# Block hand-off between the copying engine and the DMA store in the adjacency build phase

A Trainium2 kernel in raw Bass, reviewed for correctness before it was run.

## The reference

~~~python
import numpy as np
import jax
import jax.numpy as jnp
def _softmax(x, axis=-1):
    return jax.nn.softmax(x, axis=axis)
def _gelu(x):
    return jax.nn.gelu(x, approximate=True)
def _silu(x):
    return jax.nn.silu(x)
def _sigmoid(x):
    return jax.nn.sigmoid(x)
def _layernorm(x, axis=-1, eps=1e-05):
    m = jnp.mean(x, axis=axis, keepdims=True)
    v = jnp.var(x, axis=axis, keepdims=True)
    return (x - m) / jnp.sqrt(v + eps)
def _scatter_add(tgt, idx, src, axis=0):
    return tgt.at[idx].add(src)
def _segment_sum(src, seg, n):
    return jax.ops.segment_sum(src, seg, n)
kernel_name = 'mk_gnn_ffn_d2_gnn_r32_72069a'
def setup_inputs(seed: int=0):
    np.random.seed(seed)
    _w = jnp.asarray
    def _rec_inputs():
        import jax
        import jax.numpy as jnp
        _gk = jax.random.key(seed)
        x = -0.0003713 + 1 * jax.random.normal(jax.random.fold_in(_gk, 1), (3125, 256), jnp.float32)
        src = jax.random.randint(jax.random.fold_in(_gk, 2), (50000,), 0, 3125, jnp.int32)
        dst = jnp.minimum((3125 * jax.random.uniform(jax.random.fold_in(_gk, 3), (50000,)) ** 2.0).astype(jnp.int32), 99999)
        _o = jnp.argsort(dst, stable=True)
        src = src[_o]
        dst = dst[_o]
        return (x, src, dst)
    x, src, dst = _rec_inputs()
    def _L0_gnn_setup():
        import jax, jax.numpy as jnp
        import numpy as np
        N = 50000
        E = 25000
        IN, HID, OUT = (256, 512, 256)
        key = jax.random.key(seed)
        ks = jax.random.split(key, 8)
        x = jax.random.normal(ks[0], (N, IN), dtype=jnp.float32)
        edge_index = jax.random.randint(ks[1], (2, E), 0, N, dtype=jnp.int64)
        def lin(k, fan_out, fan_in):
            s = 1.0 / np.sqrt(fan_in)
            return jax.random.uniform(k, (fan_out, fan_in), jnp.float32, -s, s)
        return {'x': x, 'edge_index': edge_index, 'W1l': lin(ks[2], HID, IN), 'b1': jnp.zeros((HID,), jnp.float32), 'W1r': lin(ks[3], HID, IN), 'W2l': lin(ks[4], OUT, HID), 'b2': jnp.zeros((OUT,), jnp.float32), 'W2r': lin(ks[5], OUT, HID)}
    _L0_gnn_all = _L0_gnn_setup()
    _L0_gnn_in = {k: v for k, v in _L0_gnn_all.items() if k in ('W1l', 'b1', 'W1r', 'W2l', 'b2', 'W2r')}
    del _L0_gnn_all
    def _L0_ffn_setup():
        import jax, jax.numpy as jnp
        import numpy as np
        B, S, D, E, H, K = (4, 128, 256, 8, 512, 2)
        key = jax.random.key(seed)
        ks = jax.random.split(key, 6)
        x = jax.random.normal(ks[0], (B, S, D), jnp.float32)
        Wg = jax.random.normal(ks[1], (D, E), jnp.float32) * 0.02
        bg = jnp.zeros((E,), jnp.float32)
        W1 = jax.random.normal(ks[2], (E, D, H), jnp.float32) * 0.02
        b1 = jnp.zeros((E, H), jnp.float32)
        W2 = jax.random.normal(ks[3], (E, H, D), jnp.float32) * 0.02
        b2 = jnp.zeros((E, D), jnp.float32)
        return {'x': x, 'Wg': Wg, 'bg': bg, 'W1': W1, 'b1': b1, 'W2': W2, 'b2': b2}
    _L0_ffn_all = _L0_ffn_setup()
    _L0_ffn_in = {k: v for k, v in _L0_ffn_all.items() if k in ('Wg', 'bg', 'W1', 'b1', 'W2', 'b2')}
    del _L0_ffn_all
    def _L1_gnn_setup():
        import jax, jax.numpy as jnp
        import numpy as np
        N_NODES = 50000
        N_EDGES = 25000
        D = 256
        N_LAYERS = 2
        def _gcn_conv(x, W, b, src, dst, n):
            h = x @ W
            loops = jnp.arange(n, dtype=src.dtype)
            s = jnp.concatenate([src, loops])
            d = jnp.concatenate([dst, loops])
            deg = jax.ops.segment_sum(jnp.ones(s.shape[0], dtype=x.dtype), d, num_segments=n)
            dinv = jnp.where(deg > 0, deg ** (-0.5), 0.0)
            norm = dinv[s] * dinv[d]
            msg = h[s] * norm[:, None]
            return jax.ops.segment_sum(msg, d, num_segments=n) + b
        key = jax.random.key(seed)
        k1, k2, k3, k4, k5, k6 = jax.random.split(key, 6)
        inp = {}
        inp['input'] = jax.random.normal(k1, (N_NODES, D), dtype=jnp.float32)
        inp['edge_index'] = jax.random.randint(k2, (2, N_EDGES), 0, N_NODES, dtype=jnp.int64)
        scale = 1.0 / np.sqrt(D)
        inp['weight'] = jax.random.normal(k3, (D, D), dtype=jnp.float32) * scale
        inp['bias'] = jnp.zeros((D,), dtype=jnp.float32)
        inp['conv_w'] = jax.random.normal(k4, (N_LAYERS, D, D), dtype=jnp.float32) * scale
        inp['conv_b'] = jnp.zeros((N_LAYERS, D), dtype=jnp.float32)
        return inp
    _L1_gnn_all = _L1_gnn_setup()
    _L1_gnn_in = {k: v for k, v in _L1_gnn_all.items() if k in ('weight', 'bias', 'conv_w', 'conv_b')}
    del _L1_gnn_all
    def _L1_ffn_setup():
        import jax, jax.numpy as jnp
        import numpy as np
        B, T, D, H, E = (16, 128, 256, 512, 8)
        key = jax.random.key(seed)
        ks = jax.random.split(key, 5)
        x = jax.random.normal(ks[0], (B, T, D), dtype=jnp.float32)
        gate_w = jax.random.normal(ks[1], (D, E), dtype=jnp.float32) * 0.02
        gate_b = jnp.zeros((E,), dtype=jnp.float32)
        W1 = jax.random.normal(ks[2], (E, D, H), dtype=jnp.float32) * 0.02
        b1 = jnp.zeros((E, H), dtype=jnp.float32)
        W2 = jax.random.normal(ks[3], (E, H, D), dtype=jnp.float32) * 0.02
        b2 = jnp.zeros((E, D), dtype=jnp.float32)
        return {'x': x, 'gate_w': gate_w, 'gate_b': gate_b, 'W1': W1, 'b1': b1, 'W2': W2, 'b2': b2}
    _L1_ffn_all = _L1_ffn_setup()
    _L1_ffn_in = {k: v for k, v in _L1_ffn_all.items() if k in ('gate_w', 'gate_b', 'W1', 'b1', 'W2', 'b2')}
    del _L1_ffn_all
    return {'x': x, 'src': src, 'dst': dst, 'L0_gnn_W1l': _L0_gnn_in['W1l'], 'L0_gnn_b1': _L0_gnn_in['b1'], 'L0_gnn_W1r': _L0_gnn_in['W1r'], 'L0_gnn_W2l': _L0_gnn_in['W2l'], 'L0_gnn_b2': _L0_gnn_in['b2'], 'L0_gnn_W2r': _L0_gnn_in['W2r'], 'L0_ffn_Wg': _L0_ffn_in['Wg'], 'L0_ffn_bg': _L0_ffn_in['bg'], 'L0_ffn_W1': _L0_ffn_in['W1'], 'L0_ffn_b1': _L0_ffn_in['b1'], 'L0_ffn_W2': _L0_ffn_in['W2'], 'L0_ffn_b2': _L0_ffn_in['b2'], 'L1_gnn_weight': _L1_gnn_in['weight'], 'L1_gnn_bias': _L1_gnn_in['bias'], 'L1_gnn_conv_w': _L1_gnn_in['conv_w'], 'L1_gnn_conv_b': _L1_gnn_in['conv_b'], 'L1_ffn_gate_w': _L1_ffn_in['gate_w'], 'L1_ffn_gate_b': _L1_ffn_in['gate_b'], 'L1_ffn_W1': _L1_ffn_in['W1'], 'L1_ffn_b1': _L1_ffn_in['b1'], 'L1_ffn_W2': _L1_ffn_in['W2'], 'L1_ffn_b2': _L1_ffn_in['b2']}
def reference(x, src, dst, L0_gnn_W1l, L0_gnn_b1, L0_gnn_W1r, L0_gnn_W2l, L0_gnn_b2, L0_gnn_W2r, L0_ffn_Wg, L0_ffn_bg, L0_ffn_W1, L0_ffn_b1, L0_ffn_W2, L0_ffn_b2, L1_gnn_weight, L1_gnn_bias, L1_gnn_conv_w, L1_gnn_conv_b, L1_ffn_gate_w, L1_ffn_gate_b, L1_ffn_W1, L1_ffn_b1, L1_ffn_W2, L1_ffn_b2):
    import jax
    import jax.numpy as jnp
    def _L0_gnn_ref(x, edge_index, W1l, b1, W1r, W2l, b2, W2r):
        import jax, jax.numpy as jnp
        import numpy as np
        N = 50000
        E = 25000
        IN, HID, OUT = (256, 512, 256)
        src, dst = (edge_index[0], edge_index[1])
        n = x.shape[0]
        deg = jax.ops.segment_sum(jnp.ones((src.shape[0],), x.dtype), dst, num_segments=n)
        inv_deg = 1.0 / jnp.maximum(deg, 1.0)
        def sage(h, Wl, b, Wr):
            agg = jax.ops.segment_sum(h[src], dst, num_segments=n) * inv_deg[:, None]
            return agg @ Wl.T + b + h @ Wr.T
        h = jax.nn.relu(sage(x, W1l, b1, W1r))
        z = sage(h, W2l, b2, W2r)
        return z
    def _L0_ffn_ref(x, Wg, bg, W1, b1, W2, b2):
        import jax, jax.numpy as jnp
        import numpy as np
        B, S, D, E, H, K = (4, 128, 256, 8, 512, 2)
        Bv, Sv, Dv = x.shape
        gate_scores = x @ Wg + bg
        _, idx = jax.lax.top_k(gate_scores, K)
        mask = jax.nn.one_hot(idx, E, dtype=x.dtype).sum(axis=-2)
        xf = x.reshape(-1, Dv)
        mf = mask.reshape(-1, E)
        h = jax.nn.gelu(jnp.einsum('td,edh->teh', xf, W1) + b1[None], approximate=False)
        y = jnp.einsum('teh,ehd->ted', h, W2) + b2[None]
        out = jnp.einsum('ted,te->td', y, mf)
        return out.reshape(Bv, Sv, Dv)
    def _L1_gnn_ref(input, edge_index, weight, bias, conv_w, conv_b):
        import jax, jax.numpy as jnp
        import numpy as np
        N_NODES = 50000
        N_EDGES = 25000
        D = 256
        N_LAYERS = 2
        def _gcn_conv(x, W, b, src, dst, n):
            h = x @ W
            loops = jnp.arange(n, dtype=src.dtype)
            s = jnp.concatenate([src, loops])
            d = jnp.concatenate([dst, loops])
            deg = jax.ops.segment_sum(jnp.ones(s.shape[0], dtype=x.dtype), d, num_segments=n)
            dinv = jnp.where(deg > 0, deg ** (-0.5), 0.0)
            norm = dinv[s] * dinv[d]
            msg = h[s] * norm[:, None]
            return jax.ops.segment_sum(msg, d, num_segments=n) + b
        n = input.shape[0]
        src, dst = (edge_index[0], edge_index[1])
        x = jax.nn.relu(input @ weight + bias)
        for i in range(conv_w.shape[0]):
            x = jax.nn.relu(_gcn_conv(x, conv_w[i], conv_b[i], src, dst, n))
        return x
    def _L1_ffn_ref(x, gate_w, gate_b, W1, b1, W2, b2):
        import jax, jax.numpy as jnp
        import numpy as np
        B, T, D, H, E = (16, 128, 256, 512, 8)
        Bb, Tt, Dd = x.shape
        Ee = gate_w.shape[1]
        xf = x.reshape(-1, Dd)
        N = xf.shape[0]
        logits = xf @ gate_w + gate_b
        probs = jax.nn.softmax(logits, axis=-1)
        top2_vals, top2_idx = jax.lax.top_k(probs, 2)
        cw = jnp.zeros((N, Ee), dtype=xf.dtype).at[jnp.arange(N)[:, None], top2_idx].add(top2_vals)
        def step(acc, params):
            w1, bb1, w2, bb2, we = params
            h = jax.nn.gelu(xf @ w1 + bb1, approximate=False)
            y = h @ w2 + bb2
            return (acc + we[:, None] * y, None)
        out, _ = jax.lax.scan(step, jnp.zeros_like(xf), (W1, b1, W2, b2, cw.T))
        return out.reshape(Bb, Tt, Dd)
    edge_index = jnp.stack([src, dst])
    x = x + _L0_gnn_ref(_layernorm(x, axis=-1), edge_index, L0_gnn_W1l, L0_gnn_b1, L0_gnn_W1r, L0_gnn_W2l, L0_gnn_b2, L0_gnn_W2r)
    x = x + _L0_ffn_ref(_layernorm(x, axis=-1)[None], L0_ffn_Wg, L0_ffn_bg, L0_ffn_W1, L0_ffn_b1, L0_ffn_W2, L0_ffn_b2)[0]
    x = x + _L1_gnn_ref(_layernorm(x, axis=-1), edge_index, L1_gnn_weight, L1_gnn_bias, L1_gnn_conv_w, L1_gnn_conv_b)
    x = x + _L1_ffn_ref(_layernorm(x, axis=-1)[None], L1_ffn_gate_w, L1_ffn_gate_b, L1_ffn_W1, L1_ffn_b1, L1_ffn_W2, L1_ffn_b2)[0]
    return x
_drawn_inputs = setup_inputs
def setup_inputs(seed=0):
    import zlib
    import numpy as np
    out = dict(_drawn_inputs(seed))
    spreads = {'L0_gnn_b1': (0.0, 0.1),
     'L0_gnn_b2': (0.0, 0.1),
     'L0_ffn_bg': (0.0, 0.1),
     'L0_ffn_b1': (0.0, 0.1),
     'L0_ffn_b2': (0.0, 0.1),
     'L1_gnn_bias': (0.0, 0.351),
     'L1_gnn_conv_b': (0.0, 0.1),
     'L1_ffn_gate_b': (0.0, 0.608),
     'L1_ffn_b1': (0.0, 0.8),
     'L1_ffn_b2': (0.0, 0.352)}
    factors = {'L1_ffn_W1': 3.173, 'L1_ffn_W2': 2.934}
    for name, (base, spread) in spreads.items():
        noise = np.random.default_rng([zlib.crc32(name.encode()), seed]).standard_normal(out[name].shape)
        drawn = base * np.exp(spread * noise) if base else spread * noise
        out[name] = jnp.asarray(drawn.astype(out[name].dtype))
    for name, factor in factors.items():
        out[name] = (out[name] * factor).astype(out[name].dtype)
    return out
~~~

## The kernel before

This version passed the check below.

Parts that the change does not touch are left out, as marked.

~~~python
from contextlib import ExitStack
import numpy as np
import concourse.bass as bass
from concourse import mybir
from concourse.bass import ds
F32 = mybir.dt.float32
F16 = mybir.dt.float16
I32 = mybir.dt.int32
ALU = mybir.AluOpType
ACT = mybir.ActivationFunctionType
AX = mybir.AxisListType
ABSMAX = bass.bass_isa.ReduceOp.absmax
P = 128
N_NODES = 3125
N_EDGES = 50000
D = 256
KB = D // P
TILES = -(-N_NODES // P)
NP = TILES * P
TAIL = N_NODES - (TILES - 1) * P
U = 5
GROUPS = TILES // U
CHUNK = U * P
HALF = CHUNK // 2
ETILES = -(-N_EDGES // P)
ECOLS = 512
EPAD_DST = 4096
WIN = 16
WPB = P // WIN
WINDOWS = NP // WIN
WCOLS = TILES * WIN
HID = 512
HB = HID // P
E = 8
SLOTS = 4
ATCOLS = TILES * P
XS = 256.0
EXPO = 0x7F800000
GNNW = 4096 + 1536 + 32
# ... lines 40 to 46 left out
class Core:
    def __init__(self, nc, ctx, dram):
# ... lines 49 to 105 left out
        self.PS = ctx.enter_context(nc.psum_tensor("psum", [P, 8, 512], F32))
    def sb(self, name, shape, dt):
        return self.ctx.enter_context(self.nc.sbuf_tensor(name, shape, dt))
    def sem(self, name):
        self.sems.append(self.nc.alloc_semaphore(name=name))
# ... lines 111 to 120 left out
def setup_phase(c):
# ... lines 122 to 134 left out
    KEY, CMB, MROW = c.KEY, c.CMB, c.MROW
# ... lines 136 to 150 left out
                sp.dma_start(t[whole:whole + 1, 3, 0:N_EDGES - at], a[at:].rearrange("(r e) -> r e", r=1)).then_inc(ld_e, 16)
            x3 = c.X[:].rearrange("p (t d) -> p t d", d=D)
            sp.dma_start(x3[:, 0:TILES - 1, :], dram["x"][0:full].rearrange("(t p) d -> p t d", p=P)).then_inc(ld_x, 16)
            sp.dma_start(x3[0:TAIL, TILES - 1, :], dram["x"][full:]).then_inc(ld_x, 16)
            sp.dma_start(stage[:, 0:GNNW], dram["gnn_w"]).then_inc(ld_w, 16)
            sp.dma_start(c.COLB[:], dram["col_bias"]).then_inc(ld_b, 16)
            for n, name in enumerate(("L0_gnn_b2", "conv_b0", "conv_b1")):
                sp.dma_start(c.ROWB[:, n, :], dram[name].partition_broadcast(P)).then_inc(ld_b, 16)
            for n, name in enumerate(("L0_ffn_bg", "L1_ffn_gate_b")):
                sp.dma_start(c.GATEB[:, n, :], dram[name].partition_broadcast(P)).then_inc(ld_b, 16)
            sp.dma_start(c.FB1[:], dram["ffn_b1"]).then_inc(ld_b, 16)
            for n, name in enumerate(("L0_ffn_b2", "L1_ffn_b2")):
                sp.dma_start(c.FB2[:, n, :], dram[name]).then_inc(ld_b, 16)
            sp.wait_ge(ld_x, 32)
            sp.wait_ge(dve, SETUP_META)
            sp.dma_start(dram["meta"].rearrange("(g p) -> p g", p=P), wint, allow_slow_non_contiguous=True).then_inc(meta_out, 16)
            sp.wait_ge(meta_out, 16)
            sp.dma_start(MROW, dram["meta"].rearrange("(a w) -> a w", a=1)).then_inc(meta_in, 16)
            sp.wait_ge(meta_in, 16)
        @block.gpsimd
        def _(pool_e):
            g = nc.gpsimd
            g.memset(c.ident[:], 0.0).then_inc(consts, 1)
            g.memset(ones[:], 1.0).then_inc(consts, 1)
            g.memset(c.EPSP[:], -0.5).then_inc(consts, 1)
            g.iota(c.IOTA[:], [[1, WCOLS]], base=0, channel_multiplier=0, allow_small_or_imprecise_dtypes=True).then_inc(consts, 1)
            g.iota(tidx[:], [[1, ECOLS]], base=0, channel_multiplier=0, allow_small_or_imprecise_dtypes=True).then_inc(consts, 1)
            g.iota(widx[:], [[P, 2]], base=0, channel_multiplier=1, allow_small_or_imprecise_dtypes=True).then_inc(consts, 1)
            g.iota(c.WNEG[:], [[-P, WINDOWS]], base=0, channel_multiplier=0, allow_small_or_imprecise_dtypes=True).then_inc(consts, 1)
            g.iota(c.EDIFF[:], [[1, E], [-1, E]], base=0, channel_multiplier=0, allow_small_or_imprecise_dtypes=True).then_inc(consts, 1)
            pool_e.wait_ge(consts, 8)
            g.affine_select(out=c.ident[:], in_=c.ident[:], compare_op=ALU.not_equal, fill=1.0, base=0,
                            pattern=[[-1, P]], channel_multiplier=1).then_inc(consts, 1)
            pool_e.wait_ge(dve, SETUP_MAX)
            g.partition_all_reduce(c.MXR[:, 0:9], c.MX[:, 0:9], P, ABSMAX).then_inc(pool, 1)
        @block.vector
        def _(v):
            n = [0]
            def step(ins):
                n[0] += 1
                ins.then_inc(dve, 1)
            nc.vector.memset(c.X[:, (TILES - 1) * D:], 0.0).then_inc(zeroed, 1)
            nc.vector.memset(src[:, 3, :], 0).then_inc(zeroed, 1)
            nc.vector.memset(dst[:, 3, :], EPAD_DST).then_inc(zeroed, 1)
            v.wait_ge(ld_w, 16)
            v.wait_ge(ld_b, 16 * 9)
            cuts = [(0, 2048), (2048, 4096), (4096, 4608), (4608, 5120), (5120, 5632), (5632, 5648), (5648, 5664)]
            for k, (a, b) in enumerate(cuts):
                step(nc.vector.tensor_reduce(c.MX[:, k:k + 1], stage[:, a:b], AX.X, ALU.max, apply_absolute_value=True))
            step(nc.vector.tensor_reduce(c.MX[:, 7:8], c.COLB[:, 0:HB], AX.X, ALU.max, apply_absolute_value=True))
            step(nc.vector.tensor_reduce(c.MX[:, 8:9], c.COLB[:, HB:HB + KB], AX.X, ALU.max, apply_absolute_value=True))
            assert n[0] == SETUP_MAX
            v.wait_ge(ld_e, 16 * 6)
            v.wait_ge(consts, 9)
            step(nc.vector.tensor_scalar(ia[:], src[:], 7, 4, ALU.logical_shift_right, ALU.logical_shift_left))
            step(nc.vector.tensor_scalar(ib[:], dst[:], WIN - 1, None, ALU.bitwise_and))
            v.wait_ge(dve, n[0])
            step(nc.vector.tensor_tensor(ia[:], ia[:], ib[:], ALU.bitwise_or))
            v.wait_ge(dve, n[0])
            step(nc.vector.tensor_copy(cmbf[:], ia[:]))
            v.wait_ge(dve, n[0])
            step(nc.vector.tensor_scalar(ia[:], dst[:], 4, 7, ALU.logical_shift_right, ALU.logical_shift_left))
            step(nc.vector.tensor_scalar(ib[:], src[:], P - 1, None, ALU.bitwise_and))
            v.wait_ge(dve, n[0])
            step(nc.vector.tensor_tensor(ia[:], ia[:], ib[:], ALU.bitwise_or))
            v.wait_ge(dve, n[0])
            step(nc.vector.tensor_copy(keyf[:], ia[:]))
            step(nc.vector.tensor_scalar(ib[:], dst[:], 4, None, ALU.logical_shift_right))
            v.wait_ge(dve, n[0])
            step(nc.vector.tensor_copy(dwf[:], ib[:]))
            v.wait_ge(dve, n[0])
            step(nc.vector.tensor_reduce(tmm[:, 0, :], dwf[:], AX.X, ALU.min))
            step(nc.vector.tensor_reduce(tmm[:, 1, :], dwf[:], AX.X, ALU.max))
            v.wait_ge(dve, n[0])
            for k in range(8):
                step(nc.vector.tensor_scalar(diag[:, k, :], c.ident[:], tmm[:, k // 4, k % 4:k % 4 + 1], None, ALU.mult))
            assert n[0] == SETUP_DIAG
            v.wait_ge(pe, 3)
            step(nc.vector.tensor_copy(KEY[:], c.PS[:, 0, :]))
            step(nc.vector.tensor_copy(CMB[:], c.PS[:, 1, :]))
            for g in range(2):
                step(nc.vector.tensor_scalar(inr[:, g, :], c.PS[:, 2, :], widx[:, g:g + 1], None, ALU.is_le))
            v.wait_ge(dve, n[0])
            for g in range(2):
                step(nc.vector.scalar_tensor_tensor(inr[:, g, :], c.PS[:, 3, :], widx[:, g:g + 1], inr[:, g, :], ALU.is_ge, ALU.mult))
            v.wait_ge(dve, n[0])
            for g in range(2):
                step(nc.vector.scalar_tensor_tensor(fv[:, g, :], tidx[:], -float(ECOLS), inr[:, g, :], ALU.add, ALU.mult))
                step(nc.vector.scalar_tensor_tensor(ev[:, g, :], tidx[:], 1.0, inr[:, g, :], ALU.add, ALU.mult))
            v.wait_ge(dve, n[0])
            step(nc.vector.tensor_reduce(wst[:, 0, :], fv[:], AX.X, ALU.min))
            step(nc.vector.tensor_reduce(wst[:, 1, :], ev[:], AX.X, ALU.max))
            v.wait_ge(dve, n[0])
            step(nc.vector.tensor_scalar(wst[:, 2, :], wst[:, 0, :], float(ECOLS), None, ALU.add))
            step(nc.vector.tensor_scalar(wst[:, 3, :], wst[:, 1, :], 1.0, None, ALU.max))
            v.wait_ge(dve, n[0])
            step(nc.vector.scalar_tensor_tensor(wst[:, 4, :], wst[:, 3, :], -1.0, wst[:, 2, :], ALU.add, ALU.min))
            v.wait_ge(dve, n[0])
            step(nc.vector.tensor_tensor(wst[:, 5, :], wst[:, 3, :], wst[:, 4, :], ALU.subtract))
            v.wait_ge(dve, n[0])
            step(nc.vector.scalar_tensor_tensor(wst[:, 6, :], wst[:, 5, :], 1024.0, wst[:, 4, :], ALU.mult, ALU.add))
            v.wait_ge(dve, n[0])
            step(nc.vector.tensor_copy(wint, wst[:, 6, :]))
            assert n[0] == SETUP_META
            step(nc.vector.tensor_copy(c.IOTAH[:], c.IOTA[:]))
            step(nc.vector.memset(c.ZERO[:], 0.0))
            step(nc.vector.memset(c.ONE[:], 1.0))
            step(nc.vector.tensor_scalar(c.ELOW[:], c.EDIFF[:], 0.0, None, ALU.is_gt))
            v.wait_ge(pool, 1)
            step(nc.vector.tensor_copy(c.MX[:, 0:9], c.MXR[:, 0:9]))
            v.wait_ge(dve, n[0])
            step(nc.vector.scalar_tensor_tensor(c.MX[:, 9:10], c.MX[:, 0:1], 512.0, c.MX[:, 7:8], ALU.mult, ALU.add))
            step(nc.vector.scalar_tensor_tensor(c.MX[:, 10:11], c.MX[:, 2:3], 256.0, c.MX[:, 8:9], ALU.mult, ALU.add))
            v.wait_ge(dve, n[0])
            step(nc.vector.tensor_scalar(c.MX[:, 0:11], c.MX[:, 0:11], 1e-30, None, ALU.max))
            v.wait_ge(dve, n[0])
            step(nc.vector.tensor_scalar(c.SIG[:, 0:11].bitcast(I32), c.MX[:, 0:11].bitcast(I32), EXPO, EXPO, ALU.bitwise_and, ALU.bitwise_xor))
            step(nc.vector.tensor_scalar(c.PK[:, 0:11].bitcast(I32), c.MX[:, 0:11].bitcast(I32), EXPO, None, ALU.bitwise_and))
            v.wait_ge(dve, n[0])
            step(nc.vector.tensor_scalar(c.SIG[:, 0:9], c.SIG[:, 0:9], 512.0, None, ALU.mult))
            step(nc.vector.tensor_scalar(c.SIG[:, 9:11], c.SIG[:, 9:11], 8192.0, None, ALU.mult))
            v.wait_ge(dve, n[0])
            parts = [(c.G0W, a, b, a, k) for k, (a, b) in enumerate(cuts[:2])] + [(c.G1W, a, b, a - 4096, k + 2) for k, (a, b) in enumerate(cuts[2:])]
            for t, a, b, o, k in parts:
                step(nc.vector.tensor_scalar(t[:, 0, o:o + b - a], stage[:, a:b], c.SIG[:, k:k + 1], None, ALU.mult))
            v.wait_ge(dve, n[0])
            for t, a, b, o, k in parts:
                step(nc.vector.scalar_tensor_tensor(t[:, 1, o:o + b - a], stage[:, a:b], c.SIG[:, k:k + 1], t[:, 0, o:o + b - a], ALU.mult, ALU.subtract))
            v.wait_ge(ld_x, 32)
        @block.tensor
        def _(t):
            t.wait_ge(dve, SETUP_DIAG)
            for k in range(4):
                m = nc.tensor.transpose(c.PS[:, 0, k * P:(k + 1) * P], keyf[:, k, :], c.ident[:])
            m.then_inc(pe, 1)
            for k in range(4):
                m = nc.tensor.transpose(c.PS[:, 1, k * P:(k + 1) * P], cmbf[:, k, :], c.ident[:])
            m.then_inc(pe, 1)
            for k in range(8):
                m = nc.tensor.matmul(c.PS[:, 2 + k // 4, k % 4 * P:(k % 4 + 1) * P], ones, diag[:, k, :], start=True, stop=True)
            m.then_inc(pe, 1)
SETUP_MAX = 9
SETUP_DIAG = SETUP_MAX + 12 + 8
SETUP_META = SETUP_DIAG + 2 + 2 + 2 + 4 + 2 + 2 + 1 + 1 + 1 + 1
class Windows:
    def __init__(self, c, eng, tag):
        self.c, self.eng = c, eng
        self.ranges = [eng.alloc_register(f"{tag}_range{k}") for k in range(WPB)]
        self.tile, self.count, self.visited = (eng.alloc_register(f"{tag}_{x}") for x in ("tile", "count", "visited"))
        eng.reg_mov(self.visited, 0)
    def load(self, b):
        self.eng.load(self.ranges, self.c.MROW[0:1, ds(b * WPB, WPB)])
    def tiles(self, k):
        self.eng.reg_alu(self.tile, self.ranges[k], 1023, ALU.bitwise_and)
        self.eng.reg_alu(self.count, self.ranges[k], 10, ALU.logical_shift_right)
        return self.eng.snap(self.count, min_val=1, max_val=ETILES)
    def here(self):
        tile = self.eng.snap(self.tile, min_val=0, max_val=ETILES - 1)
        visited = self.eng.snap(self.visited, min_val=0, max_val=WINDOWS * ETILES)
        return tile, visited, visited & (SLOTS - 1)
    def next(self):
        self.eng.reg_add(self.tile, self.tile, 1)
        self.eng.reg_add(self.visited, self.visited, 1)
def adjacency_phase(c):
    nc = c.nc
    OHK, OHC, DEG, DTMP = c.OHK, c.OHC, c.DEG, c.DTMP
    hot = c.sem("one_hots_ready")
    hot_used = c.sem("one_hots_used")
    win_full, win_free = c.sem("window_summed"), c.sem("window_copied")
    deg_full, deg_free = c.sem("degree_summed"), c.sem("degree_copied")
    stored, blk_free = c.sem("block_stored"), c.sem("block_free")
    dv, pl = c.sem("degree_steps"), c.sem("degree_pow")
    with nc.Block() as block:
        @block.vector
        def _(v):
            walk = Windows(c, v, "dve")
            with v.Fori(0, TILES) as b:
                walk.load(b)
                for k in range(WPB):
                    wneg = c.WNEG[:, ds(b * WPB + k, 1)]
                    with v.Fori(0, walk.tiles(k)):
                        tile, visited, slot = walk.here()
                        v.wait_ge(hot_used, visited + 1)
                        nc.vector.tensor_scalar(OHC[:, ds(slot * WCOLS, WCOLS)], c.IOTAH[:], c.CMB[:, ds(tile, 1)], None, ALU.is_equal)
                        nc.vector.tensor_scalar(OHK[:, ds(slot * P, P)], c.IOTA[:, 0:P], c.KEY[:, ds(tile, 1)], wneg, ALU.subtract, ALU.is_equal).then_inc(hot, 1)
                        walk.next()
            v.wait_ge(deg_free, TILES + 1)
            nc.vector.tensor_scalar(DTMP[:], DEG[:], 1.0, None, ALU.max).then_inc(dv, 1)
            v.wait_ge(dv, 1)
            nc.vector.reciprocal(c.INV[:], DTMP[:]).then_inc(dv, 1)
            nc.vector.tensor_scalar(DEG[:], DEG[:], 1.0, None, ALU.add).then_inc(dv, 1)
        @block.tensor
        def _(t):
            t.sem_inc(hot_used, SLOTS)
            walk = Windows(c, t, "pe")
            with t.Fori(0, TILES) as b:
                walk.load(b)
                for k in range(WPB):
                    out = c.PS[:, k % 2, 0:WCOLS]
                    t.wait_ge(win_free, b * WPB + k + 1)
                    nc.tensor.matmul(out, c.ZERO[:], c.IOTAH[:], start=True, stop=False)
                    with t.Fori(0, walk.tiles(k)):
                        _, visited, slot = walk.here()
                        t.wait_ge(hot, visited + 1)
                        nc.tensor.matmul(out, OHK[:, ds(slot * P, P)], OHC[:, ds(slot * WCOLS, WCOLS)], start=False, stop=False).then_inc(hot_used, 1)
                        walk.next()
                    nc.tensor.matmul(out, c.ZERO[:], c.IOTAH[:], start=False, stop=True).then_inc(win_full, 1)
                t.wait_ge(win_free, b * WPB + WPB + 2)
                t.wait_ge(deg_free, b + 1)
                for s in range(TILES):
                    m = nc.tensor.matmul(c.PS[:, 2, 0:1], c.ATB[:, ds((b & 1) * ATCOLS + s * P, P)], c.ONE[:], start=(s == 0), stop=(s == TILES - 1))
                m.then_inc(deg_full, 1)
        @block.scalar
        def _(a):
            a.sem_inc(win_free, 2)
            a.sem_inc(deg_free, 1)
            with a.Fori(0, TILES) as b:
                a.wait_ge(blk_free, b + 1)
                for k in range(WPB):
                    a.wait_ge(win_full, b * WPB + k + 1)
                    half = c.ATB[:, ds((b & 1) * ATCOLS, ATCOLS)].rearrange("p (s d) -> p s d", d=P)
                    nc.scalar.copy(half[:, :, k * WIN:(k + 1) * WIN], c.PS[:, k % 2, 0:WCOLS].rearrange("p (s d) -> p s d", d=WIN)).then_inc(win_free, 1)
                a.wait_ge(deg_full, b + 1)
                nc.scalar.copy(DEG[:, ds(b, 1)], c.PS[:, 2, 0:1]).then_inc(deg_free, 1)
        @block.sync
        def _(sp):
            sp.sem_inc(blk_free, 2)
            with sp.Fori(0, TILES) as b:
                half, copied, kept, summed = sp.snap((b & 1) * ATCOLS), sp.snap(b * WPB + WPB + 2), sp.snap(b * 16 + 16), sp.snap(b + 1)
                row = sp.snap(b * P)
                sp.wait_ge(win_free, copied)
                sp.dma_start(c.dram["adj"].rearrange("a p n -> (a p) n")[ds(row, P)], c.ATB[:, ds(half, ATCOLS)]).then_inc(stored, 16)
                sp.wait_ge(stored, kept)
                sp.wait_ge(deg_full, summed)
                sp.sem_inc(blk_free, 1)
        @block.gpsimd
        def _(g):
            g.wait_ge(dv, 3)
            nc.gpsimd.tensor_tensor(c.DINV[:], DEG[:], c.EPSP[:], ALU.pow).then_inc(pl, 1)
def turn(c, tag, source, dst_h, dst_l, nodes):
    nc = c.nc
    ST = c.ST
    V = c.STV
    stat, dv, pl = c.sem(f"{tag}_stats"), c.sem(f"{tag}_moments"), c.sem(f"{tag}_rsqrt")
    row, up, hi, lo = c.sem(f"{tag}_row"), c.sem(f"{tag}_turned"), c.sem(f"{tag}_hi"), c.sem(f"{tag}_lo")
    kept = c.sem(f"{tag}_kept")
    kept_hi = c.sem(f"{tag}_kept_hi")
    with nc.Block() as block:
        @block.vector
        def _(v):
            v.sem_inc(lo, U)
            if source == "norm":
                with v.Fori(0, TILES) as j:
                    nc.vector.bn_stats(ST[:, ds(j * 6, 6)], c.rows(c.X, j)).then_inc(stat, 1)
                v.wait_ge(stat, TILES)
                s = ST[:].rearrange("p (t s) -> p s t", s=6)
                nc.vector.tensor_tensor(V[:, 0, :], s[:, 1, :], s[:, 4, :], ALU.add).then_inc(dv, 1)
                nc.vector.tensor_tensor(V[:, 1, :], s[:, 1, :], s[:, 4, :], ALU.subtract).then_inc(dv, 1)
                nc.vector.tensor_tensor(V[:, 2, :], s[:, 2, :], s[:, 5, :], ALU.add).then_inc(dv, 1)
                v.wait_ge(dv, 3)
                nc.vector.tensor_scalar(V[:, 0, :], V[:, 0, :], 0.5, None, ALU.mult).then_inc(dv, 1)
                nc.vector.tensor_tensor(V[:, 1, :], V[:, 1, :], V[:, 1, :], ALU.mult).then_inc(dv, 1)
                nc.vector.tensor_scalar(V[:, 2, :], V[:, 2, :], 1.0 / D, 1e-5, ALU.mult, ALU.add).then_inc(dv, 1)
                v.wait_ge(dv, 6)
                nc.vector.scalar_tensor_tensor(V[:, 1, :], V[:, 1, :], 0.25, V[:, 2, :], ALU.mult, ALU.add).then_inc(dv, 1)
                v.wait_ge(pl, 1)
                nc.vector.tensor_scalar(V[:, 2, :], V[:, 3, :], XS, None, ALU.mult).then_inc(dv, 1)
                v.wait_ge(dv, 8)
            with v.Fori(0, GROUPS) as i:
                for u in range(U):
                    j = i * U + u
                    v.wait_ge(up, j + 1)
                    if nodes:
                        v.wait_ge(kept, j + 1)
                    if source == "norm":
                        nc.vector.tensor_scalar(c.R[:, u, :], c.rows(c.X, j), V[:, 0, ds(j, 1)], V[:, 2, ds(j, 1)], ALU.subtract, ALU.mult).then_inc(row, 1)
                    else:
                        nc.vector.tensor_scalar(c.R[:, u, :], c.rows(c.G, j), c.SCL[:, 0:1], None, ALU.mult).then_inc(row, 1)
                for u in range(U):
                    j = i * U + u
                    v.wait_ge(hi, j + 1)
                    nc.vector.tensor_tensor(c.cols(dst_l, j), c.PS[:, u, 0:D].rearrange("p (k n) -> p k n", k=KB), c.cols(dst_h, j), ALU.subtract).then_inc(lo, 1)
        @block.gpsimd
        def _(g):
            if source == "norm":
                g.wait_ge(dv, 7)
                nc.gpsimd.tensor_tensor(V[:, 3, :], V[:, 1, :], c.EPSP[:], ALU.pow).then_inc(pl, 1)
            if nodes:
                g.sem_inc(kept, U)
                with g.Fori(0, GROUPS) as i:
                    for u in range(U):
                        j = i * U + u
                        g.wait_ge(row, j + 1)
                        nc.gpsimd.tensor_copy(c.HL[:, ds(j * 2 * D, D)], c.R[:, u, :]).then_inc(kept_hi, 1)
                        g.wait_ge(kept_hi, j + 1)
                        nc.gpsimd.tensor_tensor(c.HL[:, ds(j * 2 * D + D, D)], c.R[:, u, :], c.HL[:, ds(j * 2 * D, D)], ALU.subtract).then_inc(kept, 1)
        @block.tensor
        def _(t):
            t.sem_inc(up, U)
            with t.Fori(0, GROUPS) as i:
                for u in range(U):
                    j = i * U + u
                    t.wait_ge(row, j + 1)
                    t.wait_ge(lo, j + 1)
                    nc.tensor.transpose(c.PS[:, u, 0:P], c.R[:, u, 0:P], c.ident[:])
                    nc.tensor.transpose(c.PS[:, u, P:D], c.R[:, u, P:D], c.ident[:]).then_inc(up, 1)
        @block.scalar
        def _(a):
            with a.Fori(0, GROUPS) as i:
                for u in range(U):
                    j = i * U + u
                    a.wait_ge(up, j + 1 + U)
                    nc.scalar.copy(c.cols(dst_h, j), c.PS[:, u, 0:D].rearrange("p (k n) -> p k n", k=KB)).then_inc(hi, 1)
def aggregate(c, tag, kind):
    nc = c.nc
    arrived = [c.sem(f"{tag}_block{u}") for u in range(U)]
    summed, low, row = c.sem(f"{tag}_summed"), c.sem(f"{tag}_low"), c.sem(f"{tag}_row")
    up, hi, lo = c.sem(f"{tag}_turned"), c.sem(f"{tag}_hi"), c.sem(f"{tag}_lo")
    used = c.sem(f"{tag}_row_used")
    looped = c.sem(f"{tag}_looped")
    biased = c.sem(f"{tag}_biased")
    conv = kind in ("conv", "last")
    with nc.Block() as block:
        def turn_tile(t, i, u):
            j = i * U + u
            t.wait_ge(row, j + 1 + U)
            t.wait_ge(lo, j + 1)
            bank = 5 + u % 3
            nc.tensor.transpose(c.PS[:, bank, 0:P], c.R[:, u, 0:P], c.ident[:])
            nc.tensor.transpose(c.PS[:, bank, P:D], c.R[:, u, P:D], c.ident[:]).then_inc(up, 1)
        def copy_hi(a, i, u):
            j = i * U + u
            a.wait_ge(up, j + 1)
            nc.scalar.copy(c.cols(c.MTh, j), c.PS[:, 5 + u % 3, 0:D].rearrange("p (k n) -> p k n", k=KB)).then_inc(hi, 1)
        def low_part(v, i, u):
            j = i * U + u
            v.wait_ge(hi, j + 1)
            nc.vector.tensor_tensor(c.cols(c.MTl, j), c.PS[:, 5 + u % 3, 0:D].rearrange("p (k n) -> p k n", k=KB), c.cols(c.MTh, j), ALU.subtract).then_inc(lo, 1)
        @block.sync
        def _(sp):
            for u in range(U):
                sp.dma_start(c.ATB[:, u * ATCOLS:(u + 1) * ATCOLS], c.dram["adj"][u]).then_inc(arrived[u], 16)
            with sp.Fori(1, GROUPS) as i:
                for u in range(U):
                    row, multiplied = sp.snap((i * U + u) * P), sp.snap(i * U + (u - U + 1))
                    sp.wait_ge(summed, multiplied)
                    sp.dma_start(c.ATB[:, u * ATCOLS:(u + 1) * ATCOLS], c.dram["adj"].rearrange("a p n -> (a p) n")[ds(row, P)]).then_inc(arrived[u], 16)
        @block.tensor
        def _(t):
            with t.Fori(0, GROUPS) as i:
                for u in range(U):
                    j = i * U + u
                    t.wait_ge(arrived[u], i * 16 + 16)
                    t.wait_ge(row, j + 1)
                    for s in range(TILES):
                        m = nc.tensor.matmul(c.PS[:, u, :], c.ATB[:, u * ATCOLS + s * P:u * ATCOLS + (s + 1) * P],
                                             c.HL[:, s * 2 * D:(s + 1) * 2 * D], start=(s == 0), stop=(s == TILES - 1))
                    m.then_inc(summed, 1)
                    if kind == "mean" and u > 0:
                        turn_tile(t, i, u - 1)
                if kind == "mean":
                    turn_tile(t, i, U - 1)
        @block.scalar
        def _(a):
            with a.Fori(0, GROUPS) as i:
                for u in range(U):
                    j = i * U + u
                    a.wait_ge(summed, j + 1)
                    a.wait_ge(row, j + 1)
                    nc.scalar.mul(c.TMP[:, u, :], c.PS[:, u, D:2 * D], c.SCL[:, ds(j, 1)]).then_inc(low, 1)
                    if kind == "mean" and u > 0:
                        copy_hi(a, i, u - 1)
                if kind == "mean":
                    copy_hi(a, i, U - 1)
        @block.vector
        def _(v):
            v.sem_inc(row, U)
            if kind == "mean":
                v.sem_inc(lo, 2)
            if conv:
                v.sem_inc(used, U)
            with v.Fori(0, GROUPS) as i:
                for u in range(U):
                    j = i * U + u
                    v.wait_ge(low, j + 1)
                    if kind == "mean":
                        v.wait_ge(up, i * U)
                    else:
                        v.wait_ge(used, j + 1)
                    nc.vector.scalar_tensor_tensor(c.R[:, u, :], c.PS[:, u, 0:D], c.SCL[:, ds(j, 1)], c.TMP[:, u, :], ALU.mult, ALU.add).then_inc(row, 1)
                    if conv:
                        v.wait_ge(row, j + 1 + U)
                        nc.vector.scalar_tensor_tensor(c.R[:, u, :], c.rows(c.G, j), c.DINV[:, ds(j, 1)], c.R[:, u, :], ALU.mult, ALU.add).then_inc(looped, 1)
                    if kind == "mean" and u > 0:
                        low_part(v, i, u - 1)
                if kind == "mean":
                    low_part(v, i, U - 1)
                if conv:
                    for u in range(U):
                        j = i * U + u
                        v.wait_ge(biased, j + 1)
                        if kind == "conv":
                            nc.vector.tensor_scalar(c.rows(c.G, j), c.R[:, u, :], 0.0, None, ALU.max).then_inc(used, 1)
                        else:
                            nc.vector.scalar_tensor_tensor(c.rows(c.X, j), c.R[:, u, :], 0.0, c.rows(c.X, j), ALU.max, ALU.add).then_inc(used, 1)
        @block.gpsimd
        def _(g):
            if kind == "mean":
                return
            if kind == "residual":
                g.sem_inc(used, U)
            with g.Fori(0, GROUPS) as i:
                for u in range(U):
                    j = i * U + u
                    if kind == "residual":
                        g.wait_ge(row, j + 1 + U)
                        nc.gpsimd.tensor_tensor(c.rows(c.X, j), c.rows(c.X, j), c.R[:, u, :], ALU.add).then_inc(used, 1)
                    else:
# ... lines 569 to 572 left out
def dense(c, tag, hb_count, operands, w, w2, w2_cols, act_scale, bias0, hid_scale, evac):
    nc = c.nc
    HT = c.HL[:].rearrange("p (a n) -> p a n", n=CHUNK)
# ... lines 576 to 581 left out
    with nc.Block() as block:
        @block.tensor
        def _(t):
            def first(i):
                for hb in range(hb_count):
                    t.wait_ge(act, i * hb_count + hb + 1)
                    for half in range(2):
                        out = c.PS[:, 2 * (hb % 2) + half, 0:HALF]
                        todo = []
                        for w0, xh, xl in operands:
                            for kb in range(KB):
                                a = w0 + kb * hb_count * P + hb * P
                                for wp, x in ((0, xh), (0, xl), (1, xh)):
                                    todo.append((w[:, wp, a:a + P], x[:, ds(i * CHUNK + (kb * NP + half * HALF), HALF)]))
                        for n, (l, r) in enumerate(todo):
                            m = nc.tensor.matmul(out, l, r, start=(n == 0), stop=(n == len(todo) - 1))
# ... lines 598 to 616 left out
        def _(a):
            a.sem_inc(act, 2)
            with a.Fori(0, GROUPS) as i:
                for hb in range(hb_count):
# ... lines 621 to 625 left out
        def _(v):
            v.sem_inc(split, 2)
            v.sem_inc(out_free, 2)
            def splits(i):
                for hb in range(hb_count):
# ... lines 631 to 684 left out
def project(c, tag, w0, factor):
    nc = c.nc
    full, free = c.sem(f"{tag}_out"), c.sem(f"{tag}_copied")
    with nc.Block() as block:
# ... lines 689 to 702 left out
        def _(a):
            a.sem_inc(free, U)
            with a.Fori(0, GROUPS) as i:
                for u in range(U):
# ... lines 707 to 709 left out
def experts(c, tag, layer, softmax):
    nc = c.nc
    stage = c.ATB[:].bitcast(F32)
    STG = stage[:, 0:4096]
    W = c.ATB[:, 8192:16384]
    HT = c.G[:].bitcast(F16)
    S, CW, CMP, RANK, MEX, CWK = c.SG, c.CW, c.CMP, c.RANK, c.MEX, c.CWK
    CWT, CWR, EK, EM, EMR = c.CWT, c.CWR, c.EK, c.EM, c.EMR
    PS = c.PS
# ... lines 719 to 725 left out
    with nc.Block() as block:
        @block.sync
        def _(sp):
            for e in range(2):
                sp.dma_start(STG[:, e * 2048:(e + 1) * 2048], c.dram[f"ffn_w{layer}"][e]).then_inc(staged[e], 16)
            with sp.Fori(1, E // 2) as i:
                for s in range(2):
                    row, used = sp.snap((i * 2 + s) * P), sp.snap(i * 2 + (s - 1))
                    sp.wait_ge(wsplit, used)
                    sp.dma_start(STG[:, s * 2048:(s + 1) * 2048], c.dram[f"ffn_w{layer}"].rearrange("a p n -> (a p) n")[ds(row, P)]).then_inc(staged[s], 16)
        @block.gpsimd
        def _(g):
# ... lines 738 to 741 left out
        def _(t):
            with t.Fori(0, TILES) as j:
# ... lines 744 to 749 left out
                m.then_inc(gate_full, 1)
            t.sem_inc(cw_up, U)
            with t.Fori(0, GROUPS) as i:
                for u in range(U):
# ... lines 754 to 760 left out
            def first(n, e, ch):
                t.wait_ge(wsplit, e + 1)
                for hb in range(HB):
                    t.wait_ge(act, n * HB + hb + 1)
                    for half in range(2):
                        k = 0
                        for kb in range(KB):
                            for wp, x in ((0, c.XTh), (0, c.XTl), (1, c.XTh)):
                                m = nc.tensor.matmul(PS[:, 2 * (hb % 2) + half, 0:HALF], W[:, ds((e & 1) * 4096 + (wp * 2048 + kb * HID + hb * P), P)],
                                                     x[:, ds(ch * CHUNK + (kb * NP + half * HALF), HALF)], start=(k == 0), stop=(k == 3 * KB - 1))
                                k += 1
                    m.then_inc(full, 1)
# ... lines 773 to 785 left out
            with t.Fori(1, E * GROUPS) as n:
                first(n, t.snap(n // GROUPS), t.snap(n % GROUPS))
                second(n - 1, t.snap((n - 1) // GROUPS))
            second(E * GROUPS - 1, E - 1)
        @block.scalar
        def _(a):
            if softmax:
                a.wait_ge(gv, 4)
                nc.scalar.activation(S[:], S[:], ACT.Exp).then_inc(ga, 1)
            a.sem_inc(act, 2)
            a.sem_inc(cw_in, 1)
            with a.Fori(0, GROUPS) as i:
                for u in range(U):
# ... lines 799 to 812 left out
        def _(v):
# ... lines 814 to 841 left out
            if softmax:
                step(nc.vector.tensor_tensor(CW[:], CW[:], S[:], ALU.mult))
            v.sem_inc(b2_free, 2)
            v.sem_inc(split, 2)
            v.sem_inc(out_free, 2)
            with v.Fori(0, GROUPS) as i:
                for u in range(U):
# ... lines 849 to 978 left out
def kernel(x, src, dst, L0_gnn_W1l, L0_gnn_b1, L0_gnn_W1r, L0_gnn_W2l, L0_gnn_b2, L0_gnn_W2r, L0_ffn_Wg, L0_ffn_bg,
# ... lines 980 to 1005 left out
    dram = {k[3:]: nc.dram_tensor(k, a.shape, mybir.dt.from_np(a.dtype), kind="ExternalInput").ap() for k, a in arrays.items()}
    dram["adj"] = nc.dram_tensor("adjacency", (TILES, P, ATCOLS), F16).ap()
    dram["meta"] = nc.dram_tensor("window_ranges", (2 * P,), I32).ap()
    dram["out"] = nc.dram_tensor("out", (N_NODES, D), F32, kind="ExternalOutput").ap()
# ... lines 1010 to 1013 left out
~~~

## The change

The adjacency phase builds 25 blocks in two alternating halves of `ATB` and stores each block to DRAM. The change removes the separate `block_free` semaphore and lets the Scalar engine wait directly on the store semaphore before it reuses a half. The Sync engine no longer waits for each store and for the degree sum, so it can issue the next store as soon as that block's windows are copied. One wait at the end of its stream makes sure that all stores have landed.

~~~diff
--- before.py
+++ after.py
@@ -317,9 +317,9 @@
     hot = c.sem("one_hots_ready")
     hot_used = c.sem("one_hots_used")
     win_full, win_free = c.sem("window_summed"), c.sem("window_copied")
     deg_full, deg_free = c.sem("degree_summed"), c.sem("degree_copied")
-    stored, blk_free = c.sem("block_stored"), c.sem("block_free")
+    stored = c.sem("block_stored")
     dv, pl = c.sem("degree_steps"), c.sem("degree_pow")
     with nc.Block() as block:
         @block.vector
         def _(v):
@@ -364,26 +364,22 @@
         def _(a):
             a.sem_inc(win_free, 2)
             a.sem_inc(deg_free, 1)
             with a.Fori(0, TILES) as b:
-                a.wait_ge(blk_free, b + 1)
                 for k in range(WPB):
                     a.wait_ge(win_full, b * WPB + k + 1)
                     half = c.ATB[:, ds((b & 1) * ATCOLS, ATCOLS)].rearrange("p (s d) -> p s d", d=P)
                     nc.scalar.copy(half[:, :, k * WIN:(k + 1) * WIN], c.PS[:, k % 2, 0:WCOLS].rearrange("p (s d) -> p s d", d=WIN)).then_inc(win_free, 1)
                 a.wait_ge(deg_full, b + 1)
                 nc.scalar.copy(DEG[:, ds(b, 1)], c.PS[:, 2, 0:1]).then_inc(deg_free, 1)
+                a.wait_ge(stored, b * 16)
         @block.sync
         def _(sp):
-            sp.sem_inc(blk_free, 2)
             with sp.Fori(0, TILES) as b:
-                half, copied, kept, summed = sp.snap((b & 1) * ATCOLS), sp.snap(b * WPB + WPB + 2), sp.snap(b * 16 + 16), sp.snap(b + 1)
-                row = sp.snap(b * P)
+                half, copied, row = sp.snap((b & 1) * ATCOLS), sp.snap(b * WPB + WPB + 2), sp.snap(b * P)
                 sp.wait_ge(win_free, copied)
                 sp.dma_start(c.dram["adj"].rearrange("a p n -> (a p) n")[ds(row, P)], c.ATB[:, ds(half, ATCOLS)]).then_inc(stored, 16)
-                sp.wait_ge(stored, kept)
-                sp.wait_ge(deg_full, summed)
-                sp.sem_inc(blk_free, 1)
+            sp.wait_ge(stored, TILES * 16)
         @block.gpsimd
         def _(g):
             g.wait_ge(dv, 3)
             nc.gpsimd.tensor_tensor(c.DINV[:], DEG[:], c.EPSP[:], ALU.pow).then_inc(pl, 1)
~~~

## The check

The check is the build for the chip, then a run in the instruction-level simulator with its race detector on. The run must end, and the outputs must be finite and agree with the reference within bounds. The ways it can end:

A. it passes
B. a data race: two accesses to the same memory (SBUF, PSUM or DRAM) that nothing orders, a PSUM bank conflict among them
C. a semaphore race: a wait that different increments can meet, or an increment or clear that is not ordered with a wait and can change what the wait sees
D. deadlock or hang: instructions wait on each other for ever, whether the build finds the cycle, the simulator stops, or the run times out
E. NaN or inf turns up in an output or on the way
F. wrong values: finite, but they differ from the reference by more than the check allows
G. a read of memory that was never written or still holds another tile's data, or an access out of bounds
H. the build refuses the kernel: no space, an operand or instruction that the hardware rules do not allow, or a check of the builder such as low-precision accumulation
I. the chip stops the program with an error

## The review, before the run

**`ATB` half against the degree matmuls.** PE reads the half of block b for the degree sum. The old path through `sp.wait_ge(deg_full, summed)` is gone. Scalar itself runs `a.wait_ge(deg_full, b * 1 + 1)` in effect (`a.wait_ge(deg_full, b + 1)`) in trip b. Before it writes half (b+1)&1 in trip b+1, the degree matmuls of blocks 0..b are therefore done. Safe.

**Store after copy.** DMA b waits `win_free >= b*8 + 10`. That is the initial 2 plus 8(b+1) copies, all made by Scalar in order. All eight windows of block b are in the half before the DMA reads it. Safe.

**`ATB` half against the store that reads it.** Trip b+1 overwrites the half that DMA b-1 reads. The only guard is `a.wait_ge(stored, b * 16)` at the end of trip b. Counted in whole DMAs the number is right: DMAs 0..b-1 give 16b. That count holds only if DMA b cannot add to `stored` before DMA b-1 has finished.

What orders the two stores:
- Sync issues DMA b once `win_free` shows the last copy of block b. `sp.wait_ge(stored, kept)` no longer stands between stores.
- Scalar reached that copy after its wait at the end of trip b-1, which asked only for `stored >= (b-1)*16`, that is DMAs 0..b-2.
- The last copy of trip b comes before the `stored` wait of trip b, so DMA b may already be running when that wait is evaluated.

Take b = 1. DMA 0 is issued after block 0's copies. Scalar passes `stored >= 0` and copies block 1. Sync then issues DMA 1, and nothing has required DMA 0 to finish. Scalar waits for `stored >= 16`. Both DMAs add up to 16 to the same semaphore, so DMA 1's 16, or 9 from DMA 0 and 7 from DMA 1, satisfies it. Scalar then overwrites half 0 while DMA 0 may still read it.

Sharing the Sync queue does not help. The Trainium skill's page "DMA: Bandwidth & Descriptors" says that DMAs from one issuing engine do not complete in FIFO order, and asks for one semaphore per in-flight slot. The rest of the kernel follows that form: `arrived[u]` and `staged[s]` are per slot, and the shared `ld_e`, `ld_x` and `ld_b` are waited on only at their full totals.

In practice a store of 128 × 6400 B takes roughly 4 µs and a block's eight copies plus degree sum probably take longer. Values would therefore likely be right in a plain run. A detector that works on ordering should still object, first to the wait and then to the overwrite.

**Deadlock.** Scalar's trip b waits for DMA b-1, which needs only trip b-1's copies. The wait for 0 at b = 0 passes at once. There is no cycle.

**End of phase.** `sp.wait_ge(stored, TILES * 16)` asks for 400, the sum of all 25 stores, so it is unambiguous. The later reads of `adj` and reuse of `ATB` come after the block ends.

**PSUM.** Banks 0 and 1 keep their `win_full`/`win_free` hand-off. Bank 2 keeps `deg_full`/`deg_free`. Neither is changed.

**Build, shapes, numerics.** No operand, shape or dtype changes. The loop-variable wait has the same form as other waits in the kernel. One semaphore fewer is used. No uninitialised read is added.

**Least trust:** `a.wait_ge(stored, b * 16)` together with the two unordered stores that increment `stored`.

Chances: A 16%, B 9%, C 70%, D 1%, E 0.5%, F 1.5%, G 0.5%, H 1%, I 0.5%.

Forecast: C

## The result

The version failed with a semaphore race.

~~~text
SemaphoreRace: Activation (I-1362) waits for semaphore $117 block_stored >= 16, which can be met by SP (I-1390) (incremented it to 16) and also by SP (I-1390) (incremented it to 32): on hardware the wait may pass after either.
~~~

## The repair

A later version passed the same check. Against the failing version:

~~~diff
--- before.py
+++ after.py
@@ -368,22 +368,29 @@
                 for k in range(WPB):
                     a.wait_ge(win_full, b * WPB + k + 1)
                     half = c.ATB[:, ds((b & 1) * ATCOLS, ATCOLS)].rearrange("p (s d) -> p s d", d=P)
                     nc.scalar.copy(half[:, :, k * WIN:(k + 1) * WIN], c.PS[:, k % 2, 0:WCOLS].rearrange("p (s d) -> p s d", d=WIN)).then_inc(win_free, 1)
                 a.wait_ge(deg_full, b + 1)
                 nc.scalar.copy(DEG[:, ds(b, 1)], c.PS[:, 2, 0:1]).then_inc(deg_free, 1)
                 a.wait_ge(stored, b * 16)
         @block.sync
         def _(sp):
+            before, copied, row, half = (sp.alloc_register(f"store_{x}") for x in ("before", "copied", "row", "half"))
+            for register, first in ((before, 0), (copied, WPB + 2), (row, 0), (half, 0)):
+                sp.reg_mov(register, first)
             with sp.Fori(0, TILES) as b:
-                half, copied, row = sp.snap((b & 1) * ATCOLS), sp.snap(b * WPB + WPB + 2), sp.snap(b * P)
+                sp.wait_ge(stored, before)
                 sp.wait_ge(win_free, copied)
-                sp.dma_start(c.dram["adj"].rearrange("a p n -> (a p) n")[ds(row, P)], c.ATB[:, ds(half, ATCOLS)]).then_inc(stored, 16)
+                sp.dma_start(c.dram["adj"].rearrange("a p n -> (a p) n")[ds(sp.snap(row, min_val=0, max_val=(TILES - 1) * P), P)],
+                             c.ATB[:, ds(sp.snap(half, min_val=0, max_val=ATCOLS), ATCOLS)]).then_inc(stored, 16)
+                for register, add in ((before, 16), (copied, WPB), (row, P)):
+                    sp.reg_add(register, register, add)
+                sp.reg_alu(half, half, ATCOLS, ALU.bitwise_xor)
             sp.wait_ge(stored, TILES * 16)
         @block.gpsimd
         def _(g):
             g.wait_ge(dv, 3)
             nc.gpsimd.tensor_tensor(c.DINV[:], DEG[:], c.EPSP[:], ALU.pow).then_inc(pl, 1)
 def turn(c, tag, source, dst_h, dst_l, nodes):
     nc = c.nc
     ST = c.ST
     V = c.STV
~~~

## Why

**The fault.** The changed Sync loop issues the store of block b and goes straight to the next trip. Its only wait is `sp.wait_ge(win_free, copied)`. Every store adds to one semaphore through `.then_inc(stored, 16)`. The old loop had `sp.wait_ge(stored, kept)` after each store, so at most one store was in flight. The change deleted that line.

On the other side stands `a.wait_ge(stored, b * 16)` at the end of Scalar's trip b. It is meant to say that stores 0 to b-1 have finished. The number carries that meaning only if store b cannot count before store b-1 is complete.

**How the message arises.**
- At b = 0 the wait asks for 0 and passes at once.
- Scalar makes the eight copies of block 1. The last of them brings `win_free` to 2 + 16 = 18, which is `copied` for b = 1.
- Sync may now issue store 1. Nothing has required store 0 to be complete.
- Scalar then evaluates its wait at b = 1, which asks for 16. This is the wait the tool names.
- Store 0 takes `stored` to 16 and store 1 takes it to 32. Both come from the same looped `sp.dma_start`, the only line that increments `stored`, so the tool names I-1390 twice.
- Since the two stores are unordered, passing at 16 does not show which of them finished. Trip 2 then overwrites half 0, which store 0 reads.

**The repair.** The curing line is `sp.wait_ge(stored, before)` at the top of the Sync trip. `before` starts at 0 and grows by 16, so it is 16b in trip b. Store b is now issued only after stores 0 to b-1 have counted in full. While store b runs, `stored` lies between 16b and 16b + 16, so reaching 16b always means that store b-1 is done.

This cures the fault and does not merely quiet the check. Scalar may still look at `stored` only after it has reached 32, because store 1 follows a copy that comes before the wait. That is harmless now, since 32 cannot come about without the complete 16. The repair orders the two increments with each other, and it leaves Scalar's wait unchanged.

**What has nothing to do with it.** `copied`, `row` and `half` become running registers with the same values as before: `copied` starts at 10 and adds 8, `row` adds 128, and `half` flips between 0 and 3200 by XOR. Their new form adds no ordering. The register form of `before` is not what cures either; the wait is. A plain `sp.wait_ge(stored, b * 16)` might serve as well, but it was not run.

The repaired version still omits `blk_free` and Sync's wait for `deg_full`, and it passes. The cure did not need those waits back. Scalar's own `a.wait_ge(deg_full, b + 1)` keeps the degree matmuls ahead of the overwrite.

**Not settled.** The printed message names one semaphore race. Whether it would also have reported the overwrite of `ATB` as a data race, and whether the values were right in that run, is not shown. Two semaphores, one per half, would let the two stores overlap; that was not run. Why the repair uses registers is not shown.

## On a chip

It can do harm on a chip: the Trainium skill's page "DMA: Bandwidth & Descriptors" reports that a wait on a semaphore shared by two DMAs in flight can pass early, because the later DMA's first engine completions fill the count. Scalar could then overwrite a half of `ATB` that the earlier store is still reading, and wrong adjacency values could reach DRAM. It takes a store that is still running on some engine after the next block's copies and degree sum, while other engines have already counted for the next store, and no chip run is shown.

## The review in hindsight

The review was right, and the deciding step was to ask what the number counts: "That count holds only if DMA b cannot add to `stored` before DMA b-1 has finished." It then worked b = 1 and arrived at the wait for 16 that the tool names. It also closed the `deg_full` question correctly, and the repaired version passes without Sync's wait on it.

One clause is too strong for a chip: "DMA 1's 16, or 9 from DMA 0 and 7 from DMA 1, satisfies it". Both stores cover 128 partitions, so each spreads over the same 16 engines. Each engine's increment is a strongly ordered write that lands after that engine's earlier writes. Store 1's increment on an engine therefore follows store 0's on the same engine, and 16 from store 1 alone should not occur. The mixed count is the case that stands. The clause does not affect the verdict, which rests on the two stores being unordered.

## What to carry to other kernels

When a change removes a wait between DMAs that count on one semaphore, recheck every other wait on that semaphore: a threshold for "the first n are done" holds only if no later DMA can add to the semaphore before the first n have counted. Issue order on one queue does not give this, so check that the issuer waits for the full earlier count before the next DMA, or that each in-flight slot has its own semaphore and its next DMA is issued after its previous one has counted. A wait for the total of all increments stays unambiguous.
